# A change to a kernel

A Trainium2 kernel in raw Bass. Each change is traced through the code before it is run; then its result is given, and at the end why.

## The inputs

The reference program's inputs, by name, type and shape:

~~~text
x: float32 [16, 56, 256]
ctx_2048: float32 [16, 1500, 256]
L0_attn_w_qkv: float32 [768, 256]
L0_attn_w_out: float32 [256, 256]
L0_attn_w_c1: float32 [64, 256]
L0_attn_w_c2: float32 [1, 64]
L0_xattn_wq: float32 [256, 256]
L0_xattn_bq: float32 [256]
L0_xattn_wkv: float32 [512, 256]
L0_xattn_bkv: float32 [512]
L0_xattn_wp: float32 [256, 256]
L0_xattn_bp: float32 [256]
L0_ffn_gate_w: float32 [256, 8]
L0_ffn_gate_b: float32 [8]
L0_ffn_w1: float32 [8, 256, 1024]
L0_ffn_b1: float32 [8, 1024]
L0_ffn_w2: float32 [8, 1024, 256]
L0_ffn_b2: float32 [8, 256]
~~~

## The kernel

This version passes the check below. Parts that the changes do not touch are left out, as marked.

~~~python
from contextlib import ExitStack
import math
import numpy as np
import concourse.bass as bass
from concourse import mybir
ALU = mybir.AluOpType
ACT = mybir.ActivationFunctionType
AX = mybir.AxisListType
F32 = mybir.dt.float32
F32R = mybir.dt.float32r
BF16 = mybir.dt.bfloat16
F16 = mybir.dt.float16
U32 = mybir.dt.uint32
I32 = mybir.dt.int32
B, S, D = 16, 56, 256
M = 1500
H, DH = 16, 16
E, F = 8, 1024
P = 128
CH = D // P
SP = 64
TILES = B * SP // P
# ... lines 23 to 26 left out
PAIRS = H // 2
QW = 2 * S
VW = DH + 1
CHUNKS, MC = 3, 500
# ... lines 31 to 33 left out
FT = F // P
A_STEPS = 15
GT = 2 * B * S // P + E - 1
REGION = B * S // P
XT = E * REGION + GT - 2 * B * S // P
DUMP = XT * P
ROUTE = 14
EARLY = 5
XW = D + 4
# ... lines 43 to 45 left out
W_UP = 32.0
# ... lines 47 to 49 left out
BANK_O = 5
BANK_KV = 6
XG_BANK, H_BANK = 0, 1
Y_BANKS = (6, 5)
BANK_A = 7
W_BANKS = ((BANK_S + 1, BANK_S + 2), (BANK_T, BANK_T + 1))
def decoder_layer(nc, x_tok, x_T, ctx_T, w_qkv_T, w_out_T, wq, bq_row, w_kv_T, bk_col, bv_row, wp, bp_row,
                  gate_w, gate_b_row, w1, b1, w2, b2, rope_cos, rope_sin, head_mask, pair_mask, causal, ident, iota_row, sel,
                  before, valid, dump, iota_tiles, out):
    with ExitStack() as ctx:
        def sb(name, shape, dt=F32):
            return ctx.enter_context(nc.sbuf_tensor(name, shape, dt))[:]
        def sem(name):
            return ctx.enter_context(nc.semaphore(name))
        ps = ctx.enter_context(nc.psum_tensor("ps", [P, 8, 512], F32))
        id32 = sb("id32", [P, P])
# ... lines 66 to 73 left out
        before16 = sb("before16", [P, P], BF16)
        ones16 = sb("ones16", [P, P], BF16)
# ... lines 76 to 85 left out
        e_tab = sb("e_tab", [P, GT], I32)
# ... lines 87 to 101 left out
        zeros = sb("zeros", [P, XW])
# ... lines 103 to 118 left out
        g_den = sb("g_den", [P, 4])
        g_rec = sb("g_rec", [P, 4])
        g_gate = sb("g_gate", [P, 4])
        g_spare = sb("g_spare", [P, 4])
        g_token = sb("g_token", [P, 4], U32)
        whole = sb
        attention = ExitStack()
        def sb(name, shape, dt=F32):
            return attention.enter_context(nc.sbuf_tensor(name, shape, dt))[:]
# ... lines 128 to 140 left out
        a_x = sb("a_x", [P, D])
        a_xT = sb("a_xT", [P, CH, P])
# ... lines 143 to 155 stand in the diff
        v_sb = sb("v_sb", [P, 2, M // MT, H, VW])
        cos_sb = sb("cos_sb", [P, DH])
# ... lines 158 to 165 left out
        id_f16 = sb("id_f16", [P, QW], F16)
        nm_row = sb("nm_row", [P, KA + 1], F16)
# ... lines 168 to 210 left out
        w_am = sm[:, 0:CH, 0:2]
        w_s = sm[:, CH:2 * CH, 0:2]
# ... lines 213 to 234 stand in the diff
        dec_in = sem("dec_in")
        small_in = sem("small_in")
# ... lines 237 to 326 left out
        p_dve = sem("p_dve")
        p_pe = sem("p_pe")
# ... lines 329 to 343 stand in the diff
        y_lo_done = sem("y_lo_done")
        row_kept = sem("row_kept")
# ... lines 346 to 348 left out
        spare_zeroed = sem("spare_zeroed")
        scattered = sem("scattered")
        scattered_last = sem("scattered_last")
# ... lines 352 to 358 stand in the diff
        tx_done = sem("tx_done")
        xgT_done = sem("xgT_done")
        m1_done = sem("m1_done")
        b1_out = sem("b1_out")
        gelu_done = sem("gelu_done")
        m2_done = sem("m2_done")
        y_ready = sem("y_ready")
# ... lines 366 to 370 left out
        f_rstd = sem("f_rstd")
        f_out = [sem(f"f_out{q}") for q in range(TILES // 2)]
# ... lines 373 to 378 stand in the diff
        FOR_KV = [(wkv_raw, w_kv_T), (bk_sb[:], bk_col), (bv_b[:], bv_row)]
        FOR_DEC = [(wqkv_sb[:], w_qkv_T), (cos_sb[:], rope_cos), (sin_sb[:], rope_sin), (id32[:], ident),
# ... lines 381 to 386 left out
        W_GRID, W_INT, W_SCALED = (2, 10), (6, 17), 17
        UNIT = ((0, 0), (0, 2), (0, 1), (0, 3), (1, 2), (1, 0), (2, 0), (1, 3), (1, 1), (2, 2), (2, 3), (2, 1))
# ... lines 389 to 394 stand in the diff
            return ps[:, H_BANK + t // 2, D * (t % 2):D * (t % 2) + D]
        def key_place(par, c, g):
            return g if g == 1 else 2 * ((par + c) % 2)
# ... lines 398 to 413 left out
        at = {}
        @block.vector
        def _(dve):
            V = nc.vector
            dve.wait_ge(kv_in, 16 * len(FOR_KV))
            V.tensor_scalar(bk_sb[:], bk_sb[:], W_UP, None, ALU.mult).then_inc(bk_scaled, 1)
            V.tensor_scalar(wkv_hi[:], wkv_raw, W_UP, None, ALU.mult).then_inc(set_dve, 1)
            dve.wait_ge(set_dve, 1)
            V.scalar_tensor_tensor(wkv_lo[:], wkv_raw, W_UP, wkv_hi[:], ALU.mult, ALU.subtract).then_inc(set_dve, 1)
            def weights_grid(n):
# ... lines 424 to 431 left out
                V.tensor_tensor(w_t[n], w_nat[n], rs.unsqueeze(2).to_broadcast(shape), ALU.mult).then_inc(set_dve, 1)
            def weights_int8(n):
# ... lines 434 to 437 left out
                V.tensor_scalar(w_int[n], w_t[n], ROUND + 127.0, ROUND, ALU.min, ALU.subtract).then_inc(set_dve, 1)
                for c in range(CH):
                    V.tensor_scalar(w_diag[n][:, c], id32[:], w_s[:, c, n:n + 1], None, ALU.mult).then_inc(set_dve, 1)
# ... lines 441 to 446 left out
            def unit_step(b, par, u):
                c, g = UNIT[u]
                if g in KEYS:
# ... lines 450 to 452 left out
                    V.scalar_tensor_tensor(k_two[:, i, 1], ps[:, BANK_KV, 0:MC], bk_sb[:, g:g + 1], k_two[:, i, 0],
                                           ALU.add, ALU.subtract).then_inc(unit_out, 1)
# ... lines 455 to 573 left out
            def b_step(k, t):
# ... lines 575 to 661 left out
            def ends_of(counts):
                src = counts
                for i, step in enumerate((1, 2, 4)):
                    own(V.tensor_tensor(scan_e[:, i % 2, 4:], scan_e[:, src, 4:], scan_e[:, src, 4 - step:4 + E - step], ALU.add))
                    settle()
                    src = i % 2
# ... lines 668 to 696 left out
            def late_table():
                late = slice(EARLY, GT)
                few = slice(0, GT - EARLY)
                shape = [P, GT - EARLY, E]
                own(V.tensor_scalar(n_late[:], ps[:, BANK_A, E:2 * E], 1.0 / P, (P - 1.0) / P - 0.5 + 0.5 / P, ALU.mult, ALU.add))
                settle()
                own(V.tensor_scalar(n_late[:], n_late[:], ROUND, ROUND, ALU.add, ALU.subtract))
                settle()
                own(V.tensor_tensor(scan_e[:, 2, 4:], n_late[:], taken[:, 0:E], ALU.subtract))
                own(V.tensor_tensor(shift[:], taken[:, 1:E + 1], taken[:, 0:E], ALU.subtract))
                settle()
                own(V.tensor_tensor(n_late[:], shift[:], scan_e[:, 2, 4:], ALU.subtract))
                ends = ends_of(2)
                own(V.tensor_tensor(e_cmp[:], iota_t[:, few].unsqueeze(2).to_broadcast(shape),
                                    ends.unsqueeze(1).to_broadcast(shape), ALU.is_ge))
                settle()
                own(V.tensor_reduce(e_sum[:, late], e_cmp[:], AX.X, ALU.add))
                own(V.tensor_tensor(e_done[:], e_cmp[:], n_late[:].unsqueeze(1).to_broadcast(shape), ALU.mult))
                settle()
                own(V.tensor_scalar(e_tab[:, late], e_sum[:, late], E - 1.0, None, ALU.min))
                own(V.tensor_reduce(t_done[:, late], e_done[:], AX.X, ALU.add))
                own(V.scalar_tensor_tensor(t_row[:, late], e_sum[:, late], float(REGION), iota_t[:, few], ALU.mult, ALU.add))
                settle()
                own(V.scalar_tensor_tensor(r_tab[:, late], t_row[:, late], taken[:, 0:1], t_done[:, late], ALU.add, ALU.add))
                at["late tiles known"] = n[0]
# ... lines 722 to 767 left out
            V.tensor_tensor(ctx_lo[:, 0], ctx_raw[:, 0], ctx_hi[:, 0], ALU.subtract).then_inc(ctx_lo_done, 1)
# ... lines 769 to 793 left out
            V.tensor_scalar(base8[:], iota8[:], float(REGION * P), None, ALU.mult).then_inc(set_dve, 1)
# ... lines 795 to 806 left out
            for it in range(1, TILES - 1):
                batch(2 * it, 0, it, it + 1, True, it - 1)
                batch(2 * it + 1, 1, it, it + 1, True, it - 1)
            batch(B - 2, 0, TILES - 1, None, True, TILES - 2)
            batch(B - 1, 1, TILES - 1, None, False, TILES - 2)
            def xgT_step(g):
# ... lines 813 to 829 stand in the diff
                V.reciprocal(g_rec[:, one], g_den[:, one]).then_inc(gate_step, 1)
                dve.wait_ge(gate_step, 5 * g + 4)
                V.tensor_tensor(g_gate[:, one], g_num[:, one], g_rec[:, one], ALU.mult).then_inc(gate_step, 1)
            def y_step(g):
                q = g % 4
                e = dve.value_load(e_tab[0:1, g:g + 1], min_val=0, max_val=E - 1)
# ... lines 836 to 849 stand in the diff
            o_step(last)
            xgT_step(1)
# ... lines 852 to 887 stand in the diff
                                    ALU.add, ALU.is_equal).then_inc(hot_made, 1)
            def y_parts(k):
                g = GT - 2 + k
                dve.wait_ge(y_ready, g + 1)
                V.tensor_copy(y_hi[:, k], y_sb[:, g % 2]).then_inc(y_hi_done, 1)
                dve.wait_ge(y_hi_done, k + 1)
                V.tensor_tensor(y_lo[:, k], y_sb[:, g % 2], y_hi[:, k].bitcast(F32), ALU.subtract).then_inc(y_lo_done, 1)
# ... lines 895 to 907 stand in the diff
            h_lo_step(GT - 1, slice(4, FT), 1)
            y_step(GT - 2)
            y_parts(0)
            hot_step(1)
            y_step(GT - 1)
            y_parts(1)
            def normalise(q):
                dve.wait_ge(f_rstd, q + 1)
                for t in (2 * q, 2 * q + 1):
                    V.tensor_scalar(o_all[:, t], last_sum(t), mv8[:, t, 0:1], sm[:, 5, t:t + 1],
                                    ALU.subtract, ALU.mult).then_inc(f_out[q], 1)
            for q in range(TILES // 2):
                two = slice(2 * q, 2 * q + 2)
# ... lines 921 to 934 left out
        def _(sp):
            for dst, src in FOR_KV:
                sp.dma_start(dst, src[:]).then_inc(kv_in, 16)
            def load_x(t, first=False):
                if not first:
                    sp.wait_ge(a_y_done, t)
                sp.dma_start(a_x[:], x_tok[bass.ds(t, 1)].rearrange("a p n -> (a p) n")).then_inc(x_in, 16)
                sp.dma_start(a_xT[:], x_T[bass.ds(t, 1)].rearrange("a p c n -> (a p) c n")).then_inc(x_in, 16)
            def load_ctx(b, j, c, first=False):
                if not first:
                    sp.wait_ge(ctx_lo_done, CHUNKS * b + c - 1)
                sp.dma_start(ctx_raw[:, (CHUNKS * j + c) % 2], ctx_T[bass.ds(b, 1), c].rearrange("a p c n -> (a p) c n")).then_inc(ctx_in[(CHUNKS * j + c) % 2], 16)
# ... lines 947 to 957 left out
            for dst, src in FOR_DEC:
                sp.dma_start(dst, src[:]).then_inc(dec_in, 16)
            for n, src in enumerate((wq, wp)):
                sp.dma_start(w_nat[n], src[:]).then_inc(w_nat_in, 16)
            load_ctx(0, 0, 1, True)
            for dst, src in SMALL:
                sp.dma_start(dst, src[:]).then_inc(small_in, 16)
# ... lines 965 to 967 left out
            sp.dma_start(k_st[KS:KA].rearrange("p a r n -> p (a r) n")[:, 1:, 0:M],
                         k_st[KS:KA, 0, 0:1, 0:M].to_broadcast([KA - KS, 2 * PAIRS - 1, M])).then_inc(ones_in, 16)
# ... lines 970 to 979 left out
            def clear(rows, done, it, q):
                sp.dma_start(rows[bass.ds(it, 1), :, 2 * q:2 * q + 2].rearrange("a p e n -> (a p) e n"),
                             zeros[:].unsqueeze(1).to_broadcast([P, 2, XW])).then_inc(done, 16)
            def keep_x2(t, kept):
                sp.wait_ge(b_x2_kept, kept)
                sp.dma_start(sums_tiles[bass.ds(t, 1)].rearrange("a p n -> (a p) n"),
                             acc[:, bass.ds(t, 1)].rearrange("p a n -> p (a n)")).then_inc(sums_set, 16)
            def two_batches(it, first=False, last=False):
                for j in range(2):
                    b, b_next = 2 * it + 1 + j, 2 * it + 2 + j
                    for u in KEY_UNITS:
                        if u == 8 and j == 1 and not last:
                            load_x(it + 2)
                        keys(b, 1 - j, u)
                        if u == 0 and j == 0 and not first:
# ... lines 995 to 1000 stand in the diff
                            load_ctx(b_next, j, (0, 5, 8).index(u))
            two_batches(0, first=True)
# ... lines 1003 to 1030 stand in the diff
                    sp.wait_ge(row_read, g - 1)
                sp.dma_start(xg[:, g % 2], xs_tiles[rows].rearrange("a p n -> (a p) n")).then_inc(xg_in[g % 2], 16)
            sp.wait_ge(st_done, CHUNKS * PAIRS * (B - 1))
            sp.wait_ge(p_dve, at["early tiles known"])
# ... lines 1035 to 1041 left out
            sp.dma_start(b2_all[:], b2.unsqueeze(0).to_broadcast([P, E, D])).then_inc(b2_in, 16)
            for g in range(2, EARLY):
# ... lines 1044 to 1046 left out
            sp.dma_start(sums_tiles[TILES - 1], acc[:, TILES - 1]).then_inc(sums_last, 16)
            sp.wait_ge(p_dve, at["late tiles known"])
            sp.wait_ge(spare_zeroed, 16)
            sp.wait_ge(scattered_last, 16 * 2)
# ... lines 1051 to 1057 stand in the diff
            for q in range(TILES // 2):
                two = slice(2 * q, 2 * q + 2)
# ... lines 1060 to 1064 left out
        def _(pool):
# ... lines 1066 to 1068 left out
            nc.gpsimd.memset(ones16[:], 1.0).then_inc(set_pool, 1)
            nc.gpsimd.memset(zeros[:], 0.0).then_inc(set_pool, 1)
# ... lines 1071 to 1079 left out
            nc.gpsimd.memset(v_sb[:, 0, :, :, DH:VW], W_UP).then_inc(set_pool, 1)
# ... lines 1081 to 1091 left out
            def kbd_step(t, batches=(0, 1)):
                pool.wait_ge(a_qkT_done, t + 1)
                for g in range(CH):
                    for j in batches:
                        nc.gpsimd.tensor_tensor(
                            a_kbd[:, j, g],
                            a_qkT[:, CH + g, SP * j:SP * j + SP].unsqueeze(1).to_broadcast([P, HG, SP]),
                            hmask[:].unsqueeze(2).to_broadcast([P, HG, SP]), ALU.mult).then_inc(a_kbd_done, 1)
# ... lines 1100 to 1102 left out
            def b_rstd_step(t):
                pool.wait_ge(b_ln, 3 * t + 3)
                nc.gpsimd.tensor_tensor(b_rstd[:], b_ve[:], neg_half[:, 0:1], ALU.pow).then_inc(b_rstd_done, 1)
            def qbd_step(t, j, h, first=False):
                if j == 0:
                    pool.wait_ge(a_qlo_done, 2 * t + h + 1)
                if not first and h == 0:
                    pool.wait_ge(st_done, CHUNKS * PAIRS * (2 * t + j - 1))
                nc.gpsimd.tensor_tensor(
# ... lines 1112 to 1117 stand in the diff
            nc.gpsimd.tensor_copy(id_f16[:], id32[:, 0:QW]).then_inc(set_pool, 1)
            kbd_step(0, (1,))
            pool.wait_ge(small_in, 16 * len(SMALL))
            nc.gpsimd.tensor_copy(before16[:], before32).then_inc(set_pool, 1)
# ... lines 1122 to 1125 left out
            qbd_step(0, 0, 1, True)
            for h in range(2):
# ... lines 1128 to 1133 stand in the diff
                    scatter(it - 2)
                if it > 0:
# ... lines 1136 to 1147 stand in the diff
                for h in range(2):
                    qbd_step(it + 1, 1, h)
            def scatter(t):
                pool.wait_ge(tail_set, 5)
                pool.wait_ge(route, ROUTE * t + 3)
                nc.gpsimd.tensor_tensor(rows_all[:, t, D + 1:D + 2], euler[:], r_gap[:], ALU.pow).then_inc(p_pool, 1)
                pool.wait_ge(xs_zeroed, 16 * 4 * min(t + 1, REGION))
                pool.wait_ge(route, ROUTE * t + 13)
                pool.wait_ge(p_pool, t + 1)
                pool.wait_ge(b_x2_kept, t + 1)
                for k in range(2):
                    nc.gpsimd.indirect_dma_start(
                        out=xs, out_offset=bass.IndirectOffsetOnAxis(ap=slot_scatter[:, t, k:k + 1], axis=0),
                        in_=rows_all[:, t], in_offset=None).then_inc(scattered if t < TILES - 1 else scattered_last, 16)
# ... lines 1162 to 1172 stand in the diff
            ctx_lo_step(B - 1, 1, 1)
            scatter(TILES - 3)
# ... lines 1175 to 1185 stand in the diff
            for q in range(TILES // 2):
                two = slice(2 * q, 2 * q + 2)
# ... lines 1188 to 1190 left out
        def _(act):
            def copy(dst, src):
                return nc.scalar.copy(dst, src)
            def weights_step(n):
                act.wait_ge(set_pe, 2 * n + 2)
                copy((wqqT, wpqT)[n][:], ps[:, W_BANKS[n][0]].bitcast(BF16)[:, 0:CH * D].rearrange("p (c n) -> p c n", c=CH)).then_inc(set_act, 1)
                act.wait_ge(set_pe, 2 * n + 3)
                copy((swq_b, swp_b)[n][:], ps[:, W_BANKS[n][1], 0:D]).then_inc(set_act, 1)
# ... lines 1199 to 1218 left out
            def row_step(b, par, p):
                act.wait_ge(row_done, PAIRS * b + p + 1)
                copy(qbd[KS:KA, par, p].rearrange("p h s -> p (h s)"),
                     ps[KS:KA, BANK_T + CHUNKS * p % 2, TPC * QW:TPC * QW + S].bitcast(F16)).then_inc(row_out, 1)
            def exp_step(b, p, g):
                n = CHUNKS * p + g
                act.wait_ge(st_done, CHUNKS * PAIRS * b + n + 1)
                nc.scalar.activation(pT[0:MT, (PAIRS * b + p) % 3, TPC * g:TPC * g + TPC],
                                     ps[0:MT, BANK_T + n % 2, 0:TPC * QW].rearrange("p (t n) -> p t n", t=TPC),
                                     ACT.Exp, scale=1.0 / W_UP).then_inc(exp_done, 1)
            def oT_step(b, half):
                act.wait_ge(pv_done, PAIRS * b + 4 * half + 4)
                copy(oT_sb[:, b % 2, 4 * half:4 * half + 4], ps[:, BANK_O, 0:4 * QW].rearrange("p (c n) -> p c n", c=4)).then_inc(oT_done, 1)
            def a_step(k, t):
                if k == 1:
                    act.wait_ge(a_v_done, t + 1)
                    for j in range(2):
                        for hp in range(2):
                            src = ps[SP * j:SP * j + SP, BANK_A, 0:D].rearrange("p (r h d) -> p r h d", r=PAIRS, h=2)
                            copy(a_vb[SP * hp:SP * hp + SP, :, j, DH * hp:DH * hp + DH], src[:, :, hp]).then_inc(a_vb_done, 1)
                elif k == 2:
                    act.wait_ge(a_tqk_done, t + 1)
                    copy(a_qkT, ps[:, home(k, t)].rearrange("p (c n) -> p c n", c=4)).then_inc(a_qkT_done, 1)
# ... lines 1242 to 1244 left out
                elif k in (5, 6):
                    act.wait_ge(a_tp_done, 2 * t + k - 4)
                    copy(a_pT[:, 4 * (k - 5):4 * (k - 5) + 4], ps[:, home(k, t)].rearrange("p (c n) -> p c n", c=4)).then_inc(a_pT_done, 1)
                elif k == 8:
                    act.wait_ge(a_to_done, t + 1)
                    copy(a_oT, ps[:, BANK_A, 0:D].rearrange("p (c n) -> p c n", c=CH)).then_inc(a_oT_done, 1)
# ... lines 1251 to 1260 left out
            def b_step(k, t):
                if k == 1:
                    act.wait_ge(b_toq_done, t + 1)
                    copy(b_oqT, ps[:, BANK_A].bitcast(BF16)[:, 0:D].rearrange("p (c n) -> p c n", c=CH)).then_inc(b_oqT_done, 1)
                elif k == 4:
                    act.wait_ge(b_tx2_done, t + 1)
                    copy(b_x2T, ps[:, BANK_A, 0:D].rearrange("p (c n) -> p c n", c=CH)).then_inc(b_x2T_done, 1)
                    copy(acc[:, bass.ds(t, 1)].rearrange("p a n -> p (a n)"), b_x2).then_inc(b_x2_kept, 1)
# ... lines 1269 to 1321 left out
            copy(b1_col[:].rearrange("p e f -> p (e f)"), ps[:, W_BANKS[1][1], D:D + E * FT]).then_inc(b1_out, 1)
# ... lines 1323 to 1333 left out
            nc.scalar.activation(warm[:], b1_col[:, 0, 0:1], ACT.Gelu_apprx_tanh)
            def gelu_half(g, i):
                par = g % 2
                if i == 0:
                    act.wait_ge(p_dve, at["early tiles known"] if g < EARLY else at["late tiles known"])
                e = act.value_load(e_tab[0:1, g:g + 1], min_val=0, max_val=E - 1)
                if g >= 2:
                    act.wait_ge(m2_done, g - 1)
# ... lines 1342 to 1378 stand in the diff
                for t in (2 * q, 2 * q + 1):
                    nc.scalar.activation(o_all[:, t], last_sum(t), ACT.Identity, bias=sm[:, 6, t:t + 1]).then_inc(f_centre, 1)
                for t in (2 * q, 2 * q + 1):
                    act.wait_ge(f_centre, t + 1 - q)
                    nc.scalar.activation(o_all[:, t], o_all[:, t], ACT.Copy, scale=sm[:, 5, t:t + 1]).then_inc(f_out[q], 1)
        @block.tensor
        def _(pe):
            mm = nc.tensor.matmul
            def transpose(dst, src, n):
                return nc.tensor.transpose(dst, src, (id16 if src.dtype == BF16 else id32)[0:n, 0:n])
            def weights_step(n):
# ... lines 1390 to 1402 left out
                mm(ps[:, W_BANKS[n][1], 0:D], ones[:], w_diag[n].rearrange("p c n -> p (c n)"), start=True, stop=True).then_inc(set_pe, 1)
            SPLIT = ((0, 0), (0, 1), (1, 0))
# ... lines 1405 to 1570 left out
            def b_step(k, t, beside=False):
                A = ps[:, BANK_A]
                if k == 1:
                    if beside:
                        pe.wait_ge(a_masked, 2 * t + 6)
                    elif t == TILES - 1:
                        pe.wait_ge(p_dve, at["early tiles known"])
                    pe.wait_ge(b_oq_done, t + 1)
                    for c in range(CH):
                        last = transpose(A.bitcast(BF16)[:, P * c:P * c + P], b_oq[:, P * c:P * c + P], P)
                    last.then_inc(b_toq_done, 1)
                elif k == 2:
                    if beside:
                        pe.wait_ge(a_masked, 2 * t + 6)
                    pe.wait_ge(b_oqT_done, t + 1)
                    for c in range(CH):
                        last = mm(A[:, 0:D], b_oqT[:, c], wpqT[:, c], start=(c == 0), stop=(c == CH - 1))
                    last.then_inc(b_p_done, 1)
                elif k == 4:
                    if beside:
                        pe.wait_ge(a_oT_done, t + 3)
                    pe.wait_ge(b_x2_done, t + 1)
                    for c in range(CH):
                        last = transpose(A[:, P * c:P * c + P], b_x2[:, P * c:P * c + P], P)
                    last.then_inc(b_tx2_done, 1)
                elif k == 5:
                    if beside:
                        pe.wait_ge(a_y_done, t + 3)
                    pe.wait_ge(b_x2T_done, t + 1)
                    for c in range(CH):
                        last = mm(A[:, 0:E], b_x2T[:, c], gw_sb[:, c], start=(c == 0), stop=(c == CH - 1))
                    last.then_inc(b_gate_done, 1)
                elif k == 7:
                    if beside:
                        pe.wait_ge(a_q1_done, t + 3)
                    pe.wait_ge(route, ROUTE * t + 7)
                    last = mm(A[:, 0:E], before16[:], oh16[:], start=True, stop=(t == 0))
                    if t > 0:
                        last = mm(A[:, 0:E], ones16[:], ohsum[:], start=False, stop=True)
                    last.then_inc(p_pe, 1)
# ... lines 1611 to 1615 left out
            def batch(b, j, t_next, units_on, t_before):
                for slot in range(1, PAIRS + 1):
# ... lines 1618 to 1645 left out
                    else:
# ... lines 1647 to 1655 left out
                        if t_next is None and PAIRS * j + slot == 11:
                            mm(ps[:, BANK_KV, 0:E], ones16[:], oh16[:], start=True, stop=False)
                            mm(ps[:, BANK_KV, 0:E], ones16[:], ohsum[:], start=False, stop=True).then_inc(count_early, 1)
# ... lines 1659 to 1681 left out
            for it in range(1, TILES - 1):
                batch(2 * it, 0, it + 1, True, it - 1)
                batch(2 * it + 1, 1, it + 1, True, it - 1)
            batch(B - 2, 0, None, True, TILES - 2)
            batch(B - 1, 1, None, False, TILES - 2)
            def expert_of(g):
                return pe.value_load(e_tab[0:1, g:g + 1], min_val=0, max_val=E - 1)
            def tx(g):
                if g == 0:
# ... lines 1691 to 1743 stand in the diff
            for p in (PAIRS - 2, PAIRS - 1):
                pv(B - 1, 1, p)
# ... lines 1746 to 1788 stand in the diff
                    pe.wait_ge(y_lo_done, k + 1)
                    mm(last_sum(t), token_hot[:, k, t], y_hi[:, k], start=False, stop=False)
# ... lines 1791 to 1796 stand in the diff
            spread(0, 1)
            spread(1, 0)
# ... lines 1799 to 1803 left out
def dump_rows():
    row, tile, choice = np.ogrid[0:P, 0:TILES, 0:2]
    return np.where(row % SP < S, 0, DUMP + (choice * TILES + tile) * P + row).astype(np.float32)
# ... lines 1807 to 1855 left out
~~~

## The check

Each version is built for the chip and then run in the instruction-level simulator with its race detector on. The run must end, and the outputs must be finite and agree with the reference within bounds. A version can fail by a data race, a semaphore race, a deadlock, NaN or inf, wrong values, a read of memory that it has not written, or a refusal by the build. The simulator fills memory that was never written with NaN and refuses most reads of bytes that still belong to an earlier tile.

## Change 1, to the kernel above

~~~diff
--- before.py
+++ after.py
@@ -143,13 +143,11 @@
         a_xqT = sb("a_xqT", [P, CH, P], BF16)
         wkv_hi = sb("wkv_hi", [P, CH, 2 * D], F16)
         wkv_lo = sb("wkv_lo", [P, CH, 2 * D], F16)
-        sb("beside_wkv", [P, CH, D], F32)
-        sb("beside_wkv2", [P, CH, D], F32)
+        w_hl = sb("w_hl", [P, 2, F], F16)
         ctx_raw = sb("ctx_raw", [P, 2, CH, MC])
         ctx_hi = sb("ctx_hi", [P, 2, CH, MC], F16)
-        sb("beside_ctx", [P, CH, MC])
         ctx_lo = sb("ctx_lo", [P, 2, CH, MC], F16)
-        sb("beside_ctx2", [P, CH, MC])
+        w_raw = sb("w_raw", [P, 2, F])
         k_st = sb("k_st", [KA, 2, PAIRS, M + 4], F16)
         k_two = sb("k_two", [P, CH + 1, 2, MC], F16)
         q_st = sb("q_st", [KS, PAIRS, P], F16)
@@ -213,22 +211,23 @@
         w_rs = sm[:, 2 * CH:3 * CH, 0:2]
         attention.close()
         sb = whole
-        w2_sb = sb("w2_sb", [P, E, FT, D])
-        sb("to_keys", [P, 496])
-        w1_sb = sb("w1_sb", [P, 2, CH, F])
+        w2_sb = sb("w2_sb", [P, E, 2, 2 * F], F16)
+        sb("to_keys", [P, 544])
+        w1_sb = sb("w1_sb", [P, 2, CH, 2 * F], F16)
         xg = sb("xg", [P, 2, XW])
-        xgT = sb("xgT", [P, 2, CH, P])
+        xgT_hi = sb("xgT_hi", [P, 2, CH, P], F16)
+        xgT_lo = sb("xgT_lo", [P, 2, CH, P], F16)
         y_sb = sb("y_sb", [P, 2, D])
-        w2_hi = sb("w2_hi", [P, 2, FT, D], F32R)
-        h_hi = sb("h_hi", [P, 2, FT, P], F32R)
-        sb("to_values", [P, 248])
+        to_odd = sb("to_odd", [P, 376])
+        h_hi = sb("h_hi", [P, 2, FT, P], F16)
+        h_lo = sb("h_lo", [P, 2, FT, P], F16)
+        acc_odd = sb("acc_odd", [P, TILES, D])
+        sb("to_values", [P, 1920])
         b2_all = sb("b2_all", [P, E, D])
         hT = sb("hT", [P, 2, FT, P])
         g_b2 = sb("g_b2", [P, 4, D])
         token_row = sb("token_row", [P, P])
         token_hot = sb("token_hot", [P, 2, TILES, P], F32R)
-        w2_lo = sb("w2_lo", [P, 2, FT, D], F32R)
-        h_lo = sb("h_lo", [P, 2, FT, P], F32R)
         y_hi = sb("y_hi", [P, 2, D], F32R)
         y_lo = sb("y_lo", [P, 2, D], F32R)
         kv_in = sem("kv_in")
@@ -329,15 +328,16 @@
         p_pool = sem("p_pool")
         count_early = sem("count_early")
         w2_in = sem("w2_in")
-        w2_ahead = sem("w2_ahead")
         route = sem("route")
         w1_in = [sem(f"w1_in{i}") for i in range(2)]
         xs_zeroed = sem("xs_zeroed")
         sums_set = sem("sums_set")
         sums_last = sem("sums_last")
         row_made = sem("row_made")
-        w2_hi_done = sem("w2_hi_done")
-        w2_lo_done = sem("w2_lo_done")
+        raw_in = [sem(f"raw_in{k}") for k in range(2)]
+        w_parts_made = sem("w_parts_made")
+        w_parts_out = sem("w_parts_out")
+        odd_in = sem("odd_in")
         h_hi_done = sem("h_hi_done")
         h_lo_done = sem("h_lo_done")
         y_hi_done = sem("y_hi_done")
@@ -352,7 +352,7 @@
         xg_in = [sem(f"xg_in{i}") for i in range(2)]
         b1_in = sem("b1_in")
         b2_in = sem("b2_in")
-        added = sem("added")
+        added = [sem(f"added{k}") for k in range(2)]
         gate_step = sem("gate_step")
         gate_done = sem("gate_done")
         row_read = sem("row_read")
@@ -373,6 +373,10 @@
         k_dram = nc.dram_tensor("k_dram", (CH + 1, P, 2, MC), F16).ap()
         xs = nc.dram_tensor("xs", (DUMP + 2 * TILES * P, XW), F32).ap()
         sums = nc.dram_tensor("sums", ((TILES + 1) * P, D), F32).ap()
+        sums_odd = nc.dram_tensor("sums_odd", ((TILES + 1) * P, D), F32).ap()
+        w1_parts = nc.dram_tensor("w1_parts", (E, CH, P, 2 * F), F16).ap()
+        w2_parts = nc.dram_tensor("w2_parts", (E, 2, P, 2 * F), F16).ap()
+        odd_tiles = sums_odd.rearrange("(t p) n -> t p n", p=P)
         sums_tiles = sums.rearrange("(t p) n -> t p n", p=P)
         xs_tiles = xs[0:DUMP].rearrange("(g p) n -> g p n", p=P)
         xs_rows = xs[0:E * REGION * P].rearrange("(e i p) n -> i p e n", e=E, i=REGION)
@@ -389,6 +393,10 @@
         KEY_UNITS = [u for u in range(UNITS) if UNIT[u][1] in KEYS]
         C_FREE = (9 - UNITS, 0, 4)
         W2_AHEAD = (1, 2, 1, 1, 2, 1)
+        PIECES = [(2, e, i) for e in range(E // 2) for i in range(2)] + [(1, e, i) for e in range(E) for i in range(CH)] \
+            + [(2, e, i) for e in range(E // 2, E) for i in range(2)]
+        def adds_before(g):
+            return (g + 1) // 2 if g % 2 else g // 2
         def home(k, t):
             return BANK_S if t == 0 and k in (2, 4, 6) else BANK_A
         def last_sum(t):
@@ -813,17 +821,20 @@
                 dve.wait_ge(tx_done, g + 1)
                 if g < 2:
                     dve.wait_ge(st_done, CHUNKS * PAIRS * (B - 1))
-                V.tensor_copy(xgT[:, g % 2], ps[:, XG_BANK, 0:D].rearrange("p (c n) -> p c n", c=CH)).then_inc(xgT_done, 1)
+                src = ps[:, XG_BANK, 0:D].rearrange("p (c n) -> p c n", c=CH)
+                V.tensor_copy(xgT_hi[:, g % 2], src).then_inc(xgT_done, 1)
+                dve.wait_ge(xgT_done, 2 * g + 1)
+                V.tensor_tensor(xgT_lo[:, g % 2], src, xgT_hi[:, g % 2], ALU.subtract).then_inc(xgT_done, 1)
             def gate(g):
                 row, q = xg[:, g % 2], g % 4
                 one = slice(q, q + 1)
                 if g == EARLY:
                     dve.wait_ge(p_dve, at["late tiles known"])
                 if g > EARLY:
-                    dve.wait_ge(added, 16 * (g - 3))
+                    dve.wait_ge(added[g % 2], 16 * (g // 2 - 1))
                 V.scalar_tensor_tensor(g_num[:, one], row[:, D + 2:D + 3], e_sum[:, g:g + 1], row[:, D + 1:D + 2],
                                        ALU.is_equal, ALU.max).then_inc(gate_step, 1)
-                V.tensor_scalar(g_den[:, one], row[:, D + 1:D + 2], 1.0, None, ALU.add).then_inc(gate_step, 1)
+                V.tensor_scalar(g_den[:, one], row[:, D + 1:D + 2], 1.0, W_UP, ALU.add, ALU.mult).then_inc(gate_step, 1)
                 V.tensor_scalar(g_spare[:, one], row[:, D:D + 1], 0.5, p_back[:, 2:3], ALU.is_lt, ALU.mult).then_inc(gate_step, 1)
                 dve.wait_ge(gate_step, 5 * g + 3)
                 V.scalar_tensor_tensor(g_token[:, one], row[:, D:D + 1], -1.0, g_spare[:, one], ALU.add, ALU.max).then_inc(row_read, 1)
@@ -836,14 +847,17 @@
                 if g == 0:
                     dve.wait_ge(b2_in, 16)
                 dve.wait_ge(gate_step, 5 * g + 5)
-                V.tensor_scalar(g_b2[:, q], b2_all[:, bass.ds(e, 1)].rearrange("p a n -> p (a n)"), g_gate[:, q:q + 1], None,
-                                ALU.mult).then_inc(gate_done, 1)
+                V.tensor_scalar(g_b2[:, q], b2_all[:, bass.ds(e, 1)].rearrange("p a n -> p (a n)"), g_gate[:, q:q + 1], W_UP,
+                                ALU.mult, ALU.mult).then_inc(gate_done, 1)
                 dve.wait_ge(gate_done, g + 1)
                 dve.wait_ge(m2_done, g + 1)
                 if g > 1:
-                    dve.wait_ge(added, 16 * (g - 1))
+                    dve.wait_ge(added[g % 2], 16 * (g // 2))
                 V.scalar_tensor_tensor(y_sb[:, g % 2], ps[:, Y_BANKS[g % 2], 0:D], g_gate[:, q:q + 1], g_b2[:, q],
                                        ALU.mult, ALU.add).then_inc(y_ready, 1)
+            def h_lo_step(g, fs=slice(0, FT), half=0):
+                dve.wait_ge(h_hi_done, g + 1 + half)
+                V.tensor_tensor(h_lo[:, g % 2, fs], hT[:, g % 2, fs], h_hi[:, g % 2, fs], ALU.subtract).then_inc(h_lo_done, 1)
             last = TILES - 1
             xgT_step(0)
             gate(0)
@@ -852,36 +866,31 @@
             gate(1)
             b_tail(0, last)
             b_tail(1, last)
-            y_step(0)
+            h_lo_step(0)
             b_step(2, last)
             b_tail(2, last)
+            xgT_step(2)
             b_tail(3, last)
-            xgT_step(2)
             gate(2)
-            y_step(1)
+            h_lo_step(1)
+            y_step(0)
             b_step(5, last)
             b_step(6, last)
             dve.wait_ge(p_pe, TILES + 1)
             b_step(7, last)
             xgT_step(3)
+            h_lo_step(2)
+            late_table()
+            y_step(1)
             gate(3)
-            late_table()
-            y_step(2)
             xgT_step(4)
             gate(4)
-            y_step(3)
+            y_step(2)
+            h_lo_step(3)
             xgT_step(EARLY)
             gate(EARLY)
-            y_step(EARLY - 1)
-            def w2_lo_step(g):
-                e = dve.value_load(e_tab[0:1, g:g + 1], min_val=0, max_val=E - 1)
-                dve.wait_ge(w2_hi_done, g - EARLY + 1)
-                V.tensor_tensor(w2_lo[:, g % 2], w2_sb[:, bass.ds(e, 1)].rearrange("p a f n -> p (a f) n"),
-                                w2_hi[:, g % 2].bitcast(F32), ALU.subtract).then_inc(w2_lo_done, 1)
-            def h_lo_step(g, fs=slice(0, FT), half=0):
-                dve.wait_ge(h_hi_done, g - EARLY + 1 + half)
-                V.tensor_tensor(h_lo[:, g % 2, fs], hT[:, g % 2, fs], h_hi[:, g % 2, fs].bitcast(F32),
-                                ALU.subtract).then_inc(h_lo_done, 1)
+            y_step(3)
+            h_lo_step(EARLY - 1)
             def hot_step(k):
                 for t in range(TILES):
                     V.tensor_scalar(token_hot[:, k, t], token_row[:], float(P * t + 1), xg[:, (GT - 2 + k) % 2, D:D + 1],
@@ -895,13 +904,10 @@
             for g in range(EARLY, GT):
                 if g + 1 < GT:
                     xgT_step(g + 1)
-                w2_lo_step(g)
-                if g + 1 < GT:
                     gate(g + 1)
                 if g < GT - 1:
                     h_lo_step(g)
-                    if g > EARLY:
-                        y_step(g - 1)
+                    y_step(g - 1)
             dve.wait_ge(row_kept, 1)
             hot_step(0)
             h_lo_step(GT - 1, slice(0, 4), 0)
@@ -995,6 +1001,8 @@
                             sp.wait_ge(xs_zeroed, 16 * 4 * it)
                         if u in (0, 2, 8, 11) and j == 0:
                             clear(xs_rows, xs_zeroed, it, (0, 2, 8, 11).index(u))
+                        if u == 11 and j == 1:
+                            sp.dma_start(odd_tiles[bass.ds(it, 1)].rearrange("a p n -> (a p) n"), zeros[:, 0:D]).then_inc(sums_set, 16)
                         if u == 2 and j == 1 and not first:
                             keep_x2(it - 1, it)
                         if u in (0, 5, 8):
@@ -1003,28 +1011,31 @@
             with sp.Fori(1, TILES - 2) as it:
                 two_batches(it)
             two_batches(TILES - 2, last=True)
-            sp.dma_start(xs_tiles[E * REGION:].rearrange("g p n -> p g n"),
-                         zeros[:].unsqueeze(1).to_broadcast([P, XT - E * REGION, XW])).then_inc(spare_zeroed, 16)
-            sp.dma_start(sums_tiles[TILES], zeros[:, 0:D]).then_inc(sums_set, 16)
-            half = FT // 2
-            ahead = [(e, f) for e in range(E // 2) for f in (0, half)]
+            ahead = [(e, i) for e in range(E // 2) for i in range(2)]
             sp.wait_ge(a_qlo_done, 2 * TILES)
             sp.wait_ge(a_x1_kept, TILES)
             for u, pieces in zip(KEY_UNITS, W2_AHEAD):
                 keys(B - 1, 1, u)
-                for e, f in ahead[:pieces]:
-                    sp.dma_start(w2_sb[:, e, f:f + half], w2[e, :, f:f + half]).then_inc(w2_ahead, 16)
+                sp.wait_ge(w_parts_out, 16 * E)
+                for e, i in ahead[:pieces]:
+                    sp.dma_start(w2_sb[:, e, i], w2_parts[e, i]).then_inc(w2_in, 16)
                 ahead = ahead[pieces:]
             sp.wait_ge(unit_done, UNITS * B)
             sp.wait_ge(ctx_lo_done, CHUNKS * B)
+            sp.wait_ge(w_parts_out, 16 * len(PIECES))
             for e in range(E // 2, E):
-                sp.dma_start(w2_sb[:, e], w2[e]).then_inc(w2_in, 16)
+                sp.dma_start(w2_sb[:, e], w2_parts[e].rearrange("i p n -> p i n")).then_inc(w2_in, 16)
+            sp.dma_start(xs_tiles[E * REGION:].rearrange("g p n -> p g n"),
+                         zeros[:].unsqueeze(1).to_broadcast([P, XT - E * REGION, XW])).then_inc(spare_zeroed, 16)
+            sp.dma_start(sums_tiles[TILES], zeros[:, 0:D]).then_inc(sums_set, 16)
+            for t in (TILES - 1, TILES):
+                sp.dma_start(odd_tiles[t], zeros[:, 0:D]).then_inc(sums_set, 16)
             keep_x2(TILES - 2, TILES - 1)
             def load_w1(g):
                 e = sp.value_load(e_tab[0:1, g:g + 1], min_val=0, max_val=E - 1)
                 if g >= 2:
                     sp.wait_ge(m1_done, 2 * g - 2)
-                sp.dma_start(w1_sb[:, g % 2], w1[bass.ds(e, 1)].rearrange("a p c n -> (a p) c n")).then_inc(w1_in[g % 2], 16)
+                sp.dma_start(w1_sb[:, g % 2], w1_parts[bass.ds(e, 1)].rearrange("a c p n -> p (a c) n")).then_inc(w1_in[g % 2], 16)
             def load_xg(g):
                 rows = bass.ds(sp.value_load(r_tab[0:1, g:g + 1], min_val=0, max_val=XT - 1), 1)
                 if g >= 2:
@@ -1051,7 +1062,9 @@
             for g in range(EARLY, GT):
                 load_xg(g)
                 load_w1(g)
-            sp.wait_ge(added, 16 * (GT - 2))
+            sp.wait_ge(added[1], 16 * adds_before(GT - 2))
+            sp.dma_start(acc_odd[:], odd_tiles[0:TILES].rearrange("t p n -> p t n")).then_inc(odd_in, 16)
+            sp.wait_ge(added[0], 16 * (GT - 2 - adds_before(GT - 2)))
             for q in range(TILES // 2):
                 sp.dma_start(acc[:, 2 * q:2 * q + 2], sums_tiles[2 * q:2 * q + 2].rearrange("t p n -> p t n")).then_inc(sum_in[q], 16)
             out_rows = out.rearrange("(t j) p n -> j p t n", j=2)
@@ -1112,6 +1125,29 @@
                     qbd[0:KS, j, 4 * h:4 * h + 4],
                     q_st[:, 4 * h:4 * h + 4, SP * j:SP * j + S].unsqueeze(2).to_broadcast([KS, 4, 2, S]),
                     pmask[:].unsqueeze(1).unsqueeze(3).to_broadcast([KS, 4, 2, S]), ALU.mult).then_inc(qbd_done, 1)
+            def load_piece(n):
+                of, e, i = PIECES[n]
+                src = w1[e, :, i] if of == 1 else w2[e, :, 4 * i:4 * i + 4].rearrange("p f n -> p (f n)")
+                nc.gpsimd.dma_start(w_raw[:, n % 2], src).then_inc(raw_in[n % 2], 16)
+            def split_piece(n):
+                of, e, i = PIECES[n]
+                pool.wait_ge(raw_in[n % 2], 16 * (n // 2 + 1))
+                if n > 0:
+                    pool.wait_ge(w_parts_out, 16 * n)
+                raw = w_raw[:, n % 2]
+                nc.gpsimd.tensor_scalar(raw, raw, W_UP, None, ALU.mult).then_inc(w_parts_made, 1)
+                pool.wait_ge(w_parts_made, 3 * n + 1)
+                nc.gpsimd.tensor_copy(w_hl[:, 0], raw).then_inc(w_parts_made, 1)
+                pool.wait_ge(w_parts_made, 3 * n + 2)
+                nc.gpsimd.tensor_tensor(w_hl[:, 1], raw, w_hl[:, 0], ALU.subtract).then_inc(w_parts_made, 1)
+                pool.wait_ge(w_parts_made, 3 * n + 3)
+                nc.gpsimd.dma_start((w1_parts if of == 1 else w2_parts)[e, i],
+                                    w_hl[:].rearrange("p i n -> p (i n)")).then_inc(w_parts_out, 16)
+                if n + 2 < len(PIECES):
+                    load_piece(n + 2)
+            def split_pieces(it, first, last):
+                for n in range(5 * it + first, min(5 * it + last, len(PIECES))):
+                    split_piece(n)
             ctx_lo_step(0, 0, 1, True)
             pool.wait_ge(dec_in, 16 * len(FOR_DEC))
             nc.gpsimd.tensor_copy(id16[:], id32[:]).then_inc(set_pool, 1)
@@ -1128,6 +1164,8 @@
                 qbd_step(0, 1, h, True)
             pool.wait_ge(set_pe, 5)
             nc.gpsimd.memset(v_sb[:, 1, :, :, DH:VW], W_UP).then_inc(ones_v, 1)
+            load_piece(0)
+            load_piece(1)
             def iteration(it, t_before):
                 ctx_lo_step(2 * it + 1, 1, 1)
                 if it > 1:
@@ -1136,12 +1174,15 @@
                     pool.wait_ge(b_oq_done, it)
                 kbd_step(it + 1)
                 ctx_lo_step(2 * it + 1, 1, 2)
+                split_pieces(it, 0, 2)
                 ctx_lo_step(2 * it + 2, 0, 0)
                 if t_before is not None:
                     b_rstd_step(t_before)
                 ctx_lo_step(2 * it + 2, 0, 1)
+                split_pieces(it, 2, 3)
                 rstd_step(it + 1)
                 ctx_lo_step(2 * it + 2, 0, 2)
+                split_pieces(it, 3, 5)
                 qbd_step(it + 1, 0, 0)
                 ctx_lo_step(2 * it + 3, 1, 0)
                 qbd_step(it + 1, 0, 1)
@@ -1162,11 +1203,11 @@
             def add(g):
                 pool.wait_ge(row_read, g + 1)
                 pool.wait_ge(y_ready, g + 1)
-                if g > 0:
-                    pool.wait_ge(added, 16 * g)
+                if g > 1:
+                    pool.wait_ge(added[g % 2], 16 * (g // 2))
                 nc.gpsimd.indirect_dma_start(
-                    out=sums, out_offset=bass.IndirectOffsetOnAxis(ap=g_token[:, g % 4:g % 4 + 1], axis=0),
-                    in_=y_sb[:, g % 2], in_offset=None, compute_op=ALU.add).then_inc(added, 16)
+                    out=sums_odd if g % 2 else sums, out_offset=bass.IndirectOffsetOnAxis(ap=g_token[:, g % 4:g % 4 + 1], axis=0),
+                    in_=y_sb[:, g % 2], in_offset=None, compute_op=ALU.add).then_inc(added[g % 2], 16)
             iteration(0, None)
             for it in range(1, TILES - 1):
                 iteration(it, it - 1)
@@ -1175,11 +1216,11 @@
             ctx_lo_step(B - 1, 1, 2)
             b_rstd_step(TILES - 2)
             scatter(TILES - 2)
-            pool.wait_ge(sums_set, 16 * TILES)
+            b_rstd_step(TILES - 1)
+            pool.wait_ge(sums_set, 16 * (2 * TILES + 1))
             add(0)
-            b_rstd_step(TILES - 1)
+            scatter(TILES - 1)
             add(1)
-            scatter(TILES - 1)
             pool.wait_ge(sums_last, 16)
             for g in range(2, GT - 2):
                 add(g)
@@ -1342,37 +1383,28 @@
                 act.wait_ge(m1_done, 2 * g + i + 1)
                 for q in range(4):
                     last = nc.scalar.activation(hT[:, par, 4 * i + q], ps[:, H_BANK + 2 * par + i, P * q:P * q + P],
-                                                ACT.Gelu_apprx_tanh,
+                                                ACT.Gelu_apprx_tanh, scale=1.0 / W_UP,
                                                 bias=b1_col[:, bass.ds(e, 1), 4 * i + q:4 * i + q + 1].rearrange("p a n -> p (a n)"))
                 last.then_inc(gelu_done, 1)
-            gelu_half(0, 0)
-            gelu_half(0, 1)
-            b_step(1, TILES - 1)
-            gelu_half(1, 0)
-            gelu_half(1, 1)
-            b_step(4, TILES - 1)
-            def w2_hi_step(g):
-                act.wait_ge(p_dve, at["late tiles known"])
-                e = act.value_load(e_tab[0:1, g:g + 1], min_val=0, max_val=E - 1)
-                act.wait_ge(m2_done, g - 1)
-                copy(w2_hi[:, g % 2], w2_sb[:, bass.ds(e, 1)].rearrange("p a f n -> p (a f) n")).then_inc(w2_hi_done, 1)
             def h_hi_step(g, fs=slice(0, FT), half=1):
                 act.wait_ge(gelu_done, 2 * g + 1 + half)
                 copy(h_hi[:, g % 2, fs], hT[:, g % 2, fs]).then_inc(h_hi_done, 1)
-            for g in range(2, GT):
-                if g >= EARLY:
-                    w2_hi_step(g)
+            for g in range(GT):
                 if g == EARLY:
                     act.wait_ge(row_made, 1)
-                    copy(token_row[:], ps[:, BANK_O, 0:P]).then_inc(row_kept, 1)
+                    copy(token_row[:], ps[:, XG_BANK, D:D + P]).then_inc(row_kept, 1)
                 gelu_half(g, 0)
                 if g == GT - 1:
                     h_hi_step(g, slice(0, 4), 0)
                 gelu_half(g, 1)
                 if g == GT - 1:
                     h_hi_step(g, slice(4, FT), 1)
-                elif g >= EARLY:
+                else:
                     h_hi_step(g)
+                if g == 0:
+                    b_step(1, TILES - 1)
+                elif g == 1:
+                    b_step(4, TILES - 1)
             for q in (0, 2):
                 act.wait_ge(f_mean, q // 2 + 1)
                 act.wait_ge(f_rstd, q + 1)
@@ -1691,53 +1723,50 @@
                     pe.wait_ge(max_done, PAIRS * B)
                 pe.wait_ge(xg_in[g % 2], 16 * (g // 2 + 1))
                 if g > 0:
-                    pe.wait_ge(xgT_done, g)
+                    pe.wait_ge(xgT_done, 2 * g)
                 for c in range(CH):
                     last = transpose(ps[:, XG_BANK, P * c:P * c + P], xg[:, g % 2, P * c:P * c + P], P)
                 last.then_inc(tx_done, 1)
             def m1_half(g, i):
                 par = g % 2
                 pe.wait_ge(w1_in[par], 16 * (g // 2 + 1))
-                pe.wait_ge(xgT_done, g + 1)
+                pe.wait_ge(xgT_done, 2 * g + 2)
                 if g >= 2:
                     pe.wait_ge(gelu_done, 2 * g - 3 + i)
                 for q in range(4):
                     f = 4 * i + q
-                    for c in range(CH):
-                        last = mm(ps[:, H_BANK + 2 * par + i, P * q:P * q + P],
-                                  w1_sb[:, par, c, P * f:P * f + P], xgT[:, par, c],
-                                  start=(c == 0), stop=(c == CH - 1))
+                    for n, (x, w) in enumerate(SPLIT):
+                        for c in range(CH):
+                            last = mm(ps[:, H_BANK + 2 * par + i, P * q:P * q + P],
+                                      w1_sb[:, par, c, F * w + P * f:F * w + P * f + P], (xgT_hi, xgT_lo)[x][:, par, c],
+                                      start=(n == 0 and c == 0), stop=(n == 2 and c == CH - 1))
                 last.then_inc(m1_done, 1)
             def m1(g):
                 m1_half(g, 0)
                 m1_half(g, 1)
             def m2(g):
+                par = g % 2
                 if g == 0:
-                    pe.wait_ge(w2_ahead, 16 * E)
-                    pe.wait_ge(w2_in, 16 * (E - E // 2))
+                    pe.wait_ge(w2_in, 16 * (E + E // 2))
                 elif g == 1:
                     pe.wait_ge(o_read, TILES)
                 e = expert_of(g)
                 if g >= 2:
                     pe.wait_ge(y_ready, g - 1)
-                for f in range(FT):
-                    if f % 4 == 0:
-                        pe.wait_ge(gelu_done, 2 * g + f // 4 + 1)
-                    last = mm(ps[:, Y_BANKS[g % 2], 0:D], hT[:, g % 2, f],
-                              w2_sb[:, bass.ds(e, 1), f].rearrange("p a n -> p (a n)"), start=(f == 0), stop=(f == FT - 1))
-                last.then_inc(m2_done, 1)
-            def m2_split(g):
-                par = g % 2
-                pe.wait_ge(y_ready, g - 1)
-                pe.wait_ge(w2_lo_done, g - EARLY + 1)
-                pe.wait_ge(h_lo_done, g - EARLY + 1)
+                pe.wait_ge(h_lo_done, g + 1)
                 for f in range(FT):
                     if g == GT - 1 and f == 4:
-                        pe.wait_ge(h_lo_done, g - EARLY + 2)
-                    for i, (x, w) in enumerate(SPLIT):
-                        last = mm(ps[:, Y_BANKS[par], 0:D], (h_hi, h_lo)[x][:, par, f], (w2_hi, w2_lo)[w][:, par, f],
-                                  start=(f == 0 and i == 0), stop=(f == FT - 1 and i == 2))
+                        pe.wait_ge(h_lo_done, g + 2)
+                    for n, (x, w) in enumerate(SPLIT):
+                        a = F * w + D * (f % 4)
+                        last = mm(ps[:, Y_BANKS[par], 0:D], (h_hi, h_lo)[x][:, par, f],
+                                  w2_sb[:, bass.ds(e, 1), f // 4, a:a + D].rearrange("p a n -> p (a n)"),
+                                  start=(f == 0 and n == 0), stop=(f == FT - 1 and n == 2))
                 last.then_inc(m2_done, 1)
+            def carried_odd(q):
+                pe.wait_ge(odd_in, 16)
+                mm(ps[:, H_BANK + q].rearrange("p (t n) -> p t n", t=2), id32[:], acc_odd[:, 2 * q:2 * q + 2],
+                   start=True, stop=False)
             last_tile = TILES - 1
             pe.wait_ge(p_dve, at["early tiles known"])
             tx(0)
@@ -1746,43 +1775,42 @@
             o_back(last_tile)
             m1(0)
             tx(1)
+            m1_half(1, 0)
+            b_step(1, last_tile)
+            m1_half(1, 1)
+            b_step(2, last_tile)
             m2(0)
-            b_step(1, last_tile)
-            m1_half(1, 0)
-            b_step(2, last_tile)
-            m1_half(1, 1)
             tx(2)
+            m1_half(2, 0)
+            b_step(4, last_tile)
+            m1_half(2, 1)
+            b_step(5, last_tile)
             m2(1)
-            b_step(4, last_tile)
-            m1_half(2, 0)
-            b_step(5, last_tile)
-            m1_half(2, 1)
             b_step(7, last_tile)
             mm(ps[:, BANK_A, E:2 * E], ones16[:], oh16[:], start=True, stop=False)
             mm(ps[:, BANK_A, E:2 * E], ones16[:], ohsum[:], start=False, stop=True).then_inc(p_pe, 1)
+            mm(ps[:, XG_BANK, D:D + P], ones16[:], before16[:], start=True, stop=True).then_inc(row_made, 1)
             tx(3)
+            m1(3)
             m2(2)
-            m1(3)
             tx(4)
+            m1(4)
             m2(3)
-            m1(4)
             pe.wait_ge(p_dve, at["late tiles known"])
             tx(EARLY)
-            m2(EARLY - 1)
-            pe.wait_ge(y_ready, EARLY - 1)
-            mm(ps[:, BANK_O, 0:P], ones16[:], before16[:], start=True, stop=True).then_inc(row_made, 1)
             for g in range(EARLY, GT):
                 m1_half(g, 0)
                 if g + 1 < GT:
                     tx(g + 1)
                 m1_half(g, 1)
-                if g > EARLY:
-                    m2_split(g - 1)
-            m2_split(GT - 1)
+                m2(g - 1)
+            for q in (2, 3):
+                carried_odd(q)
+            m2(GT - 1)
             def carried(q):
                 pe.wait_ge(sum_in[q], 16)
                 mm(ps[:, H_BANK + q].rearrange("p (t n) -> p t n", t=2), id32[:], acc[:, 2 * q:2 * q + 2],
-                   start=True, stop=False)
+                   start=False, stop=False)
             def spread(q, k):
                 for t in (2 * q, 2 * q + 1):
                     pe.wait_ge(hot_made, TILES * k + t + 1)
@@ -1791,6 +1819,8 @@
                     last = mm(last_sum(t), token_hot[:, k, t], y_lo[:, k], start=False, stop=(k == 1 and t % 2 == 1))
                     if k == 1:
                         last.then_inc(hot_done, 1)
+            carried_odd(0)
+            carried_odd(1)
             carried(0)
             spread(0, 0)
             carried(1)
~~~

### Trace

**Step 1. Hunks in order.**
- Attention SBUF: pads become `w_hl` (4096 B) and `w_raw` (8192 B for 8000 B of pad).
- Second layout: `w2_sb` and `w1_sb` become fp16 hi/lo. `xgT_hi/lo`, `acc_odd` and the pad `to_odd` are new, `h_hi/h_lo` become fp16 and the other pads grow; `w2_hi/w2_lo` go.
- Semaphores: `raw_in[2]`, `w_parts_made`, `w_parts_out`, `odd_in`. `added` becomes a pair.
- DRAM: `sums_odd`, `w1_parts`, `w2_parts`. Helpers: `PIECES`, `adds_before`.
- DVE: `xgT_step` in two ops, gate scaled by 32, `h_lo_step` for all g, steps reordered.
- SP: zeroing of `sums_odd`, parts loads, final waits on `added[1]` and `added[0]`.
- Pool: `split_piece` and `load_piece`, `add` by parity, tail reordered.
- ACT: gelu scale, `h_hi_step` for all g, `token_row` read from `XG_BANK`.
- PE: three-term fp16 products, new order, `carried_odd`, row matmul into bank 0.

**Step 2. Layout.** Does the new overlay hit live data? `w2_sb` stays 65536 B and `to_keys` grows by 192 B, as `w_raw` does. Counting back from the keys, 65536+2176-32336 = 35376, so `wkv_hi` onward lies past the 32768 B that the early `w2_sb` loads fill. The later half waits `w_parts_out, 16 * len(PIECES)`. From `w1_sb`: 16384+2080+2048+2048+1504 = 24064, which is half of `k_st` (48128). `h_hi`, `h_lo` and `acc_odd` therefore lie on parity 1, and the pads end at 48128 as before. `h_hi` is first written after gelu(0), hence after m1(0), which PE issues after the last score matmuls. The Trainium skill on TensorE says matmuls complete in program order, so this closes.

**Step 3. Pieces.** `PIECES` has 8+16+8 = 32 entries. Iterations 0..6 cover n = 0..4, ..., 30..31, so all are split. n=0: `raw_in[0]` 16, `w_parts_made` 1, 2, 3, out 16. n=10: waits `raw_in[0]` 96 and `w_parts_out` 160. n=31: `raw_in[1]` 256, out 496. `load_piece(n + 2)` follows `w_parts_made` 3n+3. SP's wait for 128 covers the first eight pieces, which are the w2 parts of e<4. The indices `F * w + P * f` and `a = F * w + D * (f % 4)` match hi at 0:F and lo at F:2F.

**Step 4. Scale.** Hidden sums are 32 times too large; gelu takes `scale=1.0 / W_UP`. `g_den` is 32(1+s), so `g_gate` is gate/32. It cancels the 32 in m2, and `g_b2` multiplies the 32 back. The values agree.

**Step 5. h and xgT counts.** `xgT_done` is 2 per g: tx(g) waits 2g and m1 waits 2g+2. `h_hi_done` reaches 20 after g=19, then 21 and 22. `h_lo_done` follows, and m2(20) waits 21 and then 22. Reuse of `hT`, `h_hi` and `h_lo` at g is behind `m2_done, g - 1`. Each count can be reached.

**Step 6. Zeroing count.** Pool waits `sums_set` 16*17. Increments: odd tiles it=0..6 give 7, `keep_x2` t=0..6 gives 7, `sums_tiles[TILES]` gives 1, odd tiles 7 and 8 give 2. The total is 17, so the wait is met.

**Step 7. Order at the tail.** DVE y(0) needs m2(0), which needs `h_lo_done` 1, issued before it. Pool's `b_rstd_step(TILES - 1)` now stands before add(0), so a DVE tail step that waits for it is served before y(0). scatter(7) follows add(0), and y(0) precedes `b_step(5, last)`. No cycle shows in the printed lines.

**Step 8. Does gate(g) overwrite a `g_token` column still in use?** gate(4) writes column 0, which add(0) reads. Only `g > EARLY` waits on `added`. Formerly y(2), with its wait for add(0), stood before gate(4), and y(3) before gate(5). Now the order is y(1), gate(3), xgT(4), gate(4), y(2), xgT(5), gate(5), y(3). Nothing printed orders gate(4) after add(0)'s completion. gate(5) writes column 1 with only `added[0]` 16 known, and nothing orders it after add(1): load_xg(5) waits for `scattered_last`, while add(1) is issued after scatter(7). This is a possible race on the offsets; whether it is reported depends on when the offsets are taken as read.

**Step 9. Bank 0.** The row matmul writes `ps[:, XG_BANK, D:D + P]`. ACT copies it at g=5, waiting only for `row_made`. PE's tx(5) writes the same bank once the late tiles are known, and DVE's xgT(5) reads it; neither is ordered with the copy. The columns are disjoint, but the Trainium skill on PSUM says two engines on one bank and quadrant collide whichever bytes they touch. This depends on timing.

**Step 10. The last waits on the adds.** GT = 2·16·56/128 + 7 = 21, so GT-2 = 19. Pool issues add(0), add(1), then `for g in range(2, GT - 2)`, so g = 0..18. Each does `.then_inc(added[g % 2], 16)`. The odd g are 1,3,...,17, nine of them, so `added[1]` ends at 144. The even g are ten, so `added[0]` ends at 160. SP executes `sp.wait_ge(added[1], 16 * adds_before(GT - 2))`, where `adds_before(g)` returns `(g + 1) // 2 if g % 2`. For 19 that is 10, so the wait is for 160.

Could tiles 19 or 20 add more? They go through `y_parts` and `hot_step` into `spread`, not through `add`, and the former wait `16 * (GT - 2)` counted 19 adds in all. So `added[1]` stays at 144.

What hangs behind it: SP never issues the `acc_odd` load, so `odd_in` stays 0. PE stops in `carried_odd(2)` at `pe.wait_ge(odd_in, 16)`, before m2(20). DVE's y_step(20) waits for `m2_done` 21, and `sum_in` is never raised. Nothing can free SP.

**Step 11. The in-loop parity waits.** gate(6) waits `added[0]` 32 (adds 0, 2). gate(7) waits `added[1]` 32 (adds 1, 3). y(20) waits `added[0]` 160, which ten even adds give. y(19) waits `added[1]` 144, which nine odd adds give. Only the helper miscounts: half of 19 is rounded the wrong way for the odd side, and the even wait becomes 144 instead of 160.

**Step 12. Weighing.** The hang in step 10 is certain on every schedule, since the semaphore can never hold 160. Steps 8 and 9 give unordered accesses that come earlier in the run, but their report depends on timing and on how the detector treats offsets and disjoint columns. The forecast is that the run stops with SP waiting on `added[1]`; a data race reported earlier is the main alternative.

Verdict before the run: it deadlocks (chance of passing: 3 in 100).

### Result

The version failed with a data race.

~~~text
RaceCondition: Single-core race (core 0)
WRITE(g_token) without proper synchronization with prior op READ(g_token) that updates added0 to 16, but this WRITE only waited on added0 >= 0.
Prior Instruction I-4962 :  PL DMACopy out=[dt.float32@sums_set:[[256, 1152], [1, 256]]] in=[dt.float32@y_sb_set:[[512, 128], [1, 256]], dt.uint32@g_token_set:[[4, 128], [1, 1]], R[Pool_last_index_4960]] queue=qPoolDynamic mode=Copy oob_is_err=True cce_op=AluOpType.add single_packet=False ant_dge_precooked=False  update:S[added0]+=16
Current Instruction I-2163 : DVE TensorScalarPtr wait:S[gate_step]>=23 out=[dt.uint32@g_token_set:[[4, 128], [1, 1]]] in=[dt.float32@xg_set+256:[[520, 128], [1, 1]], -1, dt.float32@g_spare_set:[[4, 128], [1, 1]]] op0=AluOpType.add reverse0=False op1=AluOpType.max reverse1=False apply_transpose=False is_tensor_scalar_addr=False is_scalar_tensor_tensor=True is_tensor_tensor_scan=False negate_second_output=False  update:S[row_read]++1
~~~

## Trying a fix

Step 8 found this: gate(4), with gate_step at 5·4+3 = 23, rewrites g_token column 0 while add(0), which raises added0 to 16, may still read it. The reuse wait must start at g = 4. Step 10's helper also miscounts the odd adds: nine, not ten.

~~~diff
--- before.py
+++ after.py
@@ -397,5 +397,5 @@
             + [(2, e, i) for e in range(E // 2, E) for i in range(2)]
         def adds_before(g):
-            return (g + 1) // 2 if g % 2 else g // 2
+            return g // 2
         def home(k, t):
             return BANK_S if t == 0 and k in (2, 4, 6) else BANK_A
@@ -831,5 +831,5 @@
                 if g == EARLY:
                     dve.wait_ge(p_dve, at["late tiles known"])
-                if g > EARLY:
+                if g >= 4:
                     dve.wait_ge(added[g % 2], 16 * (g // 2 - 1))
                 V.scalar_tensor_tensor(g_num[:, one], row[:, D + 2:D + 3], e_sum[:, g:g + 1], row[:, D + 1:D + 2],
~~~

gate(4) now waits for added[0] at 16 and gate(5) for added[1] at 16, so each column's earlier add has finished. add(0) and add(1) need only y(0), y(1) and route steps issued earlier on DVE, so no cycle appears. SP's final waits become 144 and 160, both reachable. The bank 0 overlap of step 9 stays unordered, and numeric bounds or a hidden late race remain the risks. Chance of passing: 72 in 100.

The patched version failed with a data race.

~~~text
PsumBankConflict: PSUM bank conflict (core 0): PE WRITE(ps) and the earlier Activation READ(ps) both use PSUM bank 0, partitions 0-31, and nothing orders them: the earlier instruction is Activation instruction #918 and engine PE is only synchronized with Activation instructions through #908. Two engines may not access one 2048-byte PSUM bank within the same 32-partition quadrant at the same time, reads included and whether or not their bytes overlap (here partitions 0-127 on Activation and 0-127 on PE): the bank is one single-ported RAM per partition and the hardware does not arbitrate. On trn2 the NEFF runs to completion and NRT reports TRAINIUM_NC_ERROR_TYPE_PSUM_COLLISION (NRT_EXEC_COMPLETED_WITH_ERR, code 1004), a colliding read can return corrupted data and a colliding Activation or DVE write is mostly dropped; measured for every pairing of a PE write, an Activation read or write and a DVE read or write in one block, clean across quadrants and across banks. Order the two with a semaphore wait, or put them on different banks. (neuron-cc's scheduler fences such pairs, in a pass co
~~~

### A second try, on top of the first

The g_token race is gone, and step 9's fault, which it hid, now shows. The message, cut at its end, names an Activation read (#918) and a later PE write in PSUM bank 0, with PE synchronized only through #908. ACT's one printed read of XG_BANK is the token_row copy at g == EARLY. The change moved the row product there from BANK_O, and tx(3), tx(4), tx(5) write the bank without waiting for that copy; DVE's xgT reads are unordered with it too. The bank needs one user at a time. Before the product, m1_half(2, 0) already waited for xgT_done 6. So ACT should copy before gelu(3) and PE should wait for row_kept before tx(3); xgT(3) then follows through tx_done. Leaving the copy at EARLY with that wait would deadlock, since gelu(3) precedes it.

~~~diff
--- before.py
+++ after.py
@@ -1391,5 +1391,5 @@
                 copy(h_hi[:, g % 2, fs], hT[:, g % 2, fs]).then_inc(h_hi_done, 1)
             for g in range(GT):
-                if g == EARLY:
+                if g == 3:
                     act.wait_ge(row_made, 1)
                     copy(token_row[:], ps[:, XG_BANK, D:D + P]).then_inc(row_kept, 1)
@@ -1791,4 +1791,5 @@
             mm(ps[:, BANK_A, E:2 * E], ones16[:], ohsum[:], start=False, stop=True).then_inc(p_pe, 1)
             mm(ps[:, XG_BANK, D:D + P], ones16[:], before16[:], start=True, stop=True).then_inc(row_made, 1)
+            pe.wait_ge(row_kept, 1)
             tx(3)
             m1(3)
~~~

Every bank 0 access around the copy is now ordered: xgT(2), row product, copy, tx(3), xgT(3). ACT reaches g = 3 with gelu(2) and b_step(4) behind it, and PE issues the product without needing gelu(3), so no cycle appears. token_row is written earlier, likely over v_sb bytes whose readers on PE are finished. A later bank conflict or a numeric bound could still fail the run. Chance of passing: 77 in 100.

The patched version passed the check.

The pass bears out both repairs together, and neither the helper's new count nor the waits were tested alone; the patched version was not run on a chip. It cures both races. It gives up some overlap: tx(3) now stands behind ACT's copy. Two wordings need correcting. "need only y(0), y(1) and route steps" omits SP's `sums_set` and ACT's `b_x2_kept`. Of "tx(3), tx(4), tx(5)", m1(4) already put the first two, and with them xgT(3) and xgT(4), before the copy; tx(5), tx(6) and tx(7) were open. The message gives the read only as Activation #918; that it is the copy is read from the printed lines, and the pass agrees.

## Why change 1 failed

The rule comes from the first message: a write must be ordered after an earlier read of the same bytes, here through the semaphore that add(0) raises when it completes. Before the change, y_step(2) stood ahead of gate(4) and its `dve.wait_ge(added, 16 * (g - 1))` covered add(0); the guard `if g > EARLY` could leave gate(4) out.

On a chip, if add(0) had not yet read its offsets when gate(4) runs, it could add its rows at tile 4's tokens. Nothing printed orders the two.

The second message gives the rule for the second fault: two engines may not use one PSUM bank in one quadrant unless something orders them, whichever bytes they touch. Before the change the row product stood in `BANK_O`, behind `pe.wait_ge(y_ready, EARLY - 1)`. The next product there, tile 5's, waited for h_lo of tile 5, hence for a step that ACT issues after the copy.

The trace in hindsight. Steps 8 and 9 found both reported pairs. Step 12 went wrong: it ranked the hang first because their report "depends on timing". That was assumed. Both messages judge by what orders the two accesses, and no printed wait did. The first message appeared before any hang, and gate(4) stands far ahead of `carried_odd(2)`.

Step 10's arithmetic holds: `added[1]` ends at 144 against a wait for 160. By the printed lines the hang follows from that, but no run showed it, since the first try mended the helper before it could. The patched version waits for 144 on `added[1]` and 160 on `added[0]`.

Step 2 has a slip. The buffers from `wkv_hi` to `w_raw` total 32384 B, not 32336, which gives 35328, still beyond 32768.

To carry over. When a reordering moves a write into a rotating column ahead of a step whose wait had covered it, or moves a product into a PSUM bank that other engines use, check that some wait, direct or through other steps, still orders each access after the last user, and rank a missing order by where it is met in the run, not below a later certain hang.
